# A change to a kernel

A Trainium2 kernel in Tile for eight cores. Each change is traced through the code before it is run; then its result is given, and at the end why.

## The inputs

From the reference program:

~~~python
kernel_name = 'mk_vit_tower_d1_tok_img768_r4_a71a41'
~~~

The reference program's inputs, by name, type and shape, before any split over the cores:

~~~text
x: bfloat16 [32, 3, 96, 96]
L0_tok_W: bfloat16 [192, 768]
L0_tok_b: bfloat16 [192]
L0_attn_ln1_w: bfloat16 [192]
L0_attn_ln1_b: bfloat16 [192]
L0_attn_ln2_w: bfloat16 [192]
L0_attn_ln2_b: bfloat16 [192]
L0_attn_decay: bfloat16 [192]
L0_attn_first: bfloat16 [192]
L0_attn_Wk_a: bfloat16 [192, 192]
L0_attn_Wv_a: bfloat16 [192, 192]
L0_attn_Wr_a: bfloat16 [192, 192]
L0_attn_Wo_a: bfloat16 [192, 192]
L0_attn_Wk_f: bfloat16 [768, 192]
L0_attn_Wv_f: bfloat16 [192, 768]
L0_attn_Wr_f: bfloat16 [192, 192]
L0_ffn_norm1_w: bfloat16 [192]
L0_ffn_norm1_b: bfloat16 [192]
L0_ffn_qkv_w: bfloat16 [576, 192]
L0_ffn_qkv_b: bfloat16 [576]
L0_ffn_proj_w: bfloat16 [192, 192]
L0_ffn_proj_b: bfloat16 [192]
L0_ffn_norm2_w: bfloat16 [192]
L0_ffn_norm2_b: bfloat16 [192]
L0_ffn_w_gate: bfloat16 [192, 8]
L0_ffn_W1: bfloat16 [8, 192, 768]
L0_ffn_b1: bfloat16 [8, 768]
L0_ffn_W2: bfloat16 [8, 768, 192]
L0_ffn_b2: bfloat16 [8, 192]
~~~

## The kernel

This version passes the check below. Parts that the changes do not touch are left out, as marked.

~~~python
from concourse import mybir
AL = mybir.AluOpType
AF = mybir.ActivationFunctionType
AX = mybir.AxisListType
f32 = mybir.dt.float32
bf = mybir.dt.bfloat16
u32 = mybir.dt.uint32
EPS = 1e-5
NEG = -1.0e38
T = 36
NT = 144
C = 192
E = 8
HID = 768
SG = 37
def input_shard_spec():
    return {"x": (("core_a", "core_b", "hbm"), None, None, None)}
def kernel(tc, ins, outs):
    nc = tc.nc
    out = outs[0]
    with (
        tc.sbuf_pool(name="sb", bufs=1) as sp,
        tc.sbuf_pool(name="sb5", bufs=5) as sp5,
        tc.psum_pool(name="ps", bufs=1) as pp,
    ):
        def sb(name, shape, dt=f32):
            return sp.tile(shape, dt, name=name, tag=name)
        def p1(name, dt=f32):
            n = 512 if dt == f32 else 1024
            return pp.tile([128, n], dt, name=name, tag="b", bufs=7)
        fin = sb("fin", [72, 2, C], bf)
        with tc.manual_schedule():
            compute(tc, ins, sb, sp5, pp, p1, fin)
        every = sb("every", [72, 8, 2 * C], bf)
        halves = [every[36 * t:36 * t + 36] for t in range(2)]
        with tc.collective(replica_groups=[list(range(8))], shared_outs=[every[:]], sems=2) as cc:
            for t in range(2):
                cc.remote_dma_broadcast_einops(halves[t], fin[:, t, :], remote_sem=cc.sems[t],
                                               repeat="R (a u) e -> S a R (u e)", sizes={"u": 2})
            for t in range(2):
                cc.wait_inc(cc.sems[t], 16, acquire=[halves[t]])
        outv = out.rearrange("(r b) n e -> r (b n e)", r=8).rearrange("r (t p f) -> t p r f", t=2, p=36)
        for t in range(2):
            (nc.sync, nc.scalar)[t].dma_start(out=outv[t], in_=halves[t])
def compute(tc, ins, sb, sp5, pp, p1, fin):
    nc = tc.nc
    V, S, G, PE = nc.vector, nc.scalar, nc.gpsimd, nc.tensor
    row = lambda n: ins[n].rearrange("(o e) -> o e", o=1)
    fl = lambda t: t[:].rearrange("p s t -> p (s t)")
    def seg(tile, o):
        return tile[:, o:o + 6 * SG].rearrange("p (s t) -> p s t", t=SG)[:, :, 0:T]
    def as6(ap):
        return ap.rearrange("p g (i t) -> p (g i) t", t=T)
    x = ins["x"]
    dsrc = sb("dsrc", [128, 512], bf)
    V.memset(dsrc[:, 0:256].bitcast(f32), 0.0)
    V.memset(dsrc[:, 256:512].bitcast(f32), 0.0)
    dps = pp.tile([128, 512], f32, name="dps", tag="dps", bufs=1)
    def warm(n, cols=512):
        for _ in range(n):
            PE.matmul(dps[:, 0:cols], dsrc[:, 0:128], dsrc[:, 0:cols], start=True, stop=True)
    wt = sb("wt", [96, 2, 1024], bf)
    V.memset(wt[:, :, 768:1024], 0.0)
    xt = sb("xt", [128, 24, 96], bf)
    ident = sb("ident", [128, 128], bf)
    ones = sb("ones", [128, 72], bf)
    tokb = sb("tokb", [1, C], bf)
    for h in range(2):
        (nc.sync, nc.scalar)[h].dma_start(out=wt[:, h, 0:768], in_=ins["L0_tok_W"][h * 96:h * 96 + 96, :])
    G.memset(ident[:], 0.0)
    G.affine_select(out=ident[:], in_=ident[:], compare_op=AL.not_equal, fill=1.0, base=0,
                    pattern=[[-1, 128]], channel_multiplier=1)
    A_, P_, Y_ = nc.scalar, nc.gpsimd, nc.sync
# ... lines 74 to 83 stand in the diff
    for i, n in enumerate(["L0_attn_ln1_w", "L0_attn_ln1_b", "L0_attn_decay", "L0_attn_first"]):
        nc.gpsimd.dma_start(out=vecA[i:i + 1, :], in_=row(n))
    kvr = sb("kvr", [96, 4, 2, C], bf)
    for i, n in enumerate(["L0_attn_Wk_a", "L0_attn_Wv_a", "L0_attn_Wr_a", "L0_attn_Wr_f"]):
        nc.sync.dma_start(out=kvr[:, i], in_=ins[n].rearrange("(h p) k -> p h k", p=96))
    won = sb("won", [96, 2, C], bf)
    nc.sync.dma_start(out=won[:], in_=ins["L0_attn_Wo_a"].rearrange("(h p) k -> p h k", p=96))
    wkf = sb("wkf", [128, 6, C], bf)
    nc.sync.dma_start(out=wkf[:], in_=ins["L0_attn_Wk_f"].rearrange("(m p) k -> p m k", p=128))
    wvf = sb("wvf", [96, 2, HID], bf)
    nc.sync.dma_start(out=wvf[:], in_=ins["L0_attn_Wv_f"].rearrange("(h p) k -> p h k", p=96))
    for i, n in enumerate(["L0_attn_ln2_w", "L0_attn_ln2_b", "L0_ffn_norm1_w", "L0_ffn_norm1_b",
                           "L0_ffn_norm2_w", "L0_ffn_norm2_b"]):
        nc.sync.dma_start(out=vecB[i:i + 1, :], in_=row(n))
    wqkv = sb("wqkv", [96, 6, C], bf)
    nc.sync.dma_start(out=wqkv[:], in_=ins["L0_ffn_qkv_w"].rearrange("(h p) k -> p h k", p=96))
    wpn = sb("wpn", [96, 2, C], bf)
    nc.sync.dma_start(out=wpn[:], in_=ins["L0_ffn_proj_w"].rearrange("(h p) k -> p h k", p=96))
    prow = sb("prow", [1, C], bf)
    wg = sb("wg", [96, 2, E], bf)
    b2 = sb("b2", [E, C], bf)
    w1 = sb("w1", [97, E, 2, HID], bf)
    w2 = sb("w2", [128, E, 6, C], bf)
    wqk = sb("wqk", [97, 2, 2, 12, 32], bf)
    wvT = sb("wvT", [97, 2, C], bf)
    nc.sync.dma_start(out=prow[:], in_=row("L0_ffn_proj_b"))
    nc.sync.dma_start(out=wg[:], in_=ins["L0_ffn_w_gate"].rearrange("(c p) e -> p c e", p=96))
    nc.sync.dma_start(out=b2[:], in_=ins["L0_ffn_b2"][:, :])
    nc.sync.dma_start(out=w1[96:97, :, 1, :], in_=ins["L0_ffn_b1"].rearrange("(o e) h -> o e h", o=1))
    cm05 = sb("cm05", [72, 2])
    V.memset(cm05[:], -0.5)
    wpad = sb("wpad", [128, 6 * SG + 2])
    kpad = sb("kpad", [128, 6 * SG + 2])
# ... lines 117 to 123 stand in the diff
    idf = sb("idf", [72, 72])
    wtT = [sb("wtT%d" % i, [128, 2, C], bf) for i in range(4)]
# ... lines 126 to 136 stand in the diff
        for q in range(2):
            for h in range(2):
                for s in range(2):
                    pw = 2 * i + q + 8 * s
                    PE.transpose(tp[64 * s:64 * s + 64, q * C + h * 96:q * C + h * 96 + 96],
                                 wt[:, h, pw:pw + 1009:16], ident[0:96, 0:96])
        o, src = wtT[i][:], tp[:, 0:2 * C].rearrange("p (q e) -> p q e", q=2)
        if i == 3:
            S.activation(o, src, AF.Copy)
        else:
            V.tensor_copy(o, src)
    xcopy(2)
    xcopy(3)
    V.memset(mpad[:], -1.0e30)
    V.memset(mwpad[:], -1.0e30)
    V.tensor_copy(idf[:], ident[0:72, 0:72])
    V.tensor_tensor(idr[:], ident[:, 0:64], ident[:, 64:128], AL.add)
    G.memset(wqk[:].rearrange("p a b c d -> p (a b c d)").bitcast(f32), 0.0)
    class Norm:
        def __init__(self, srcs, tag, double):
            self.srcs, self.tag, self.double = srcs, tag, double
            self.st = sb("st" + tag, [72, 2, 6])
            self.mv = sb("mv" + tag, [72, 2, 2])
            self.ve = sb("ve" + tag, [72, 2])
# ... lines 161 to 166 stand in the diff
            V.bn_aggr(self.mv[:, t, :], self.st[:, t, :])
        def power(self, t):
            if self.double:
                V.tensor_scalar(self.ve[:, t:t + 1], self.mv[:, t, 1:2], 1.0 + EPS, EPS * EPS, AL.mult, AL.add)
            else:
                V.tensor_scalar(self.ve[:, t:t + 1], self.mv[:, t, 1:2], EPS, None, AL.add)
            G.tensor_tensor(self.r[:, t:t + 1], self.ve[:, t:t + 1], cm05[:, t:t + 1], AL.pow)
        def plain(self):
            ve = sb("vp" + self.tag, [72, 2])
            r = sb("rp" + self.tag, [72, 2])
# ... lines 177 to 239 stand in the diff
    for g in range(3):
        for d in (0, 64):
            PE.transpose(vp[d:d + 64, 32 + g * 4:32 + g * 4 + 4], vecA[:, g * 64:g * 64 + 64], ident[0:4, 0:4])
    colsA = sb("colsA", [96, 2, 4])
    V.tensor_copy(colsA[:], vp[0:96, 0:8].rearrange("p (c v) -> p c v", c=2))
    wu = sb("wu", [128, 3, 2])
# ... lines 246 to 268 stand in the diff
    S.activation(seg(kpad, 1), as6(kps), AF.Copy)
    S.activation(seg(vpad, 1), as6(vps), AF.Copy)
    tr = sb("tr", [128, 216])
    S.activation(tr[:], rps.rearrange("p g n -> p (g n)"), AF.Tanh, scale=0.5)
    woT = sb("woT", [128, 3, C], bf)
    wkfT = sb("wkfT", [96, 2, HID], bf)
    wvfT = sb("wvfT", [128, 6, C], bf)
    wpT = sb("wpT", [96, 2, C], bf)
    wpp = sb("wpp", [96, 2, 2, 2, 3, 16], bf)
    def t_wo(ps):
        for g in range(3):
            for oh in range(2):
                for d in (0, 64):
                    PE.transpose(ps[d:d + 64, g * C + oh * 96:g * C + oh * 96 + 96], won[:, oh, g * 64:g * 64 + 64],
                                 ident[0:96, 0:96])
        S.activation(woT[:].rearrange("p g e -> p (g e)"), ps[:, 0:3 * C], AF.Copy, scale=0.5)
    def t_wkf(ps, c):
        for m in range(6):
            PE.transpose(ps[0:96, m * 128:m * 128 + 128], wkf[:, m, c * 96:c * 96 + 96], ident[:])
        S.activation(wkfT[:, c, :], ps[0:96, 0:HID], AF.Copy)
    def t_wvf(ps, hh):
        for mm in range(3):
            m = hh * 3 + mm
            for oh in range(2):
                PE.transpose(ps[:, mm * C + oh * 96:mm * C + oh * 96 + 96], wvf[:, oh, m * 128:m * 128 + 128],
                             ident[0:96, 0:96])
        S.activation(wvfT[:, hh * 3:hh * 3 + 3, :].rearrange("p m e -> p (m e)"), ps[:, 0:3 * C], AF.Copy, scale=0.5)
    def t_q(ps, i, o, dst, **kw):
        for c in range(2):
            for oh in range(2):
                PE.transpose(ps[0:96, o + c * C + oh * 96:o + c * C + oh * 96 + 96], wqkv[:, 2 * i + oh, c * 96:c * 96 + 96],
                             ident[0:96, 0:96])
        S.activation(dst, ps[0:96, o:o + 2 * C].rearrange("p (c h d) -> p c h d", c=2, d=16), AF.Copy)
    mf = sb("mf", [128, 6 * SG + 2])
    mb = sb("mb", [128, 6 * SG + 2])
    L = 6 * SG + 1
    V.tensor_tensor_scan(mf[:, 0:L], wpad[:, 0:L], kpad[:, 0:L], NEG, AL.add, AL.max)
# ... lines 306 to 314 stand in the diff
    V.tensor_tensor(seg(mpad, 1), m1[:], seg(mb, 2), AL.max)
    Mc = seg(mpad, 1)
    ea = [sb("ea%d" % i, [128, 6, T]) for i in range(5)]
    e1f = sb("e1f", [128, 6 * T])
    e1b = sb("e1b", [128, 6 * T])
    e2f = sb("e2f", [128, 6, T], bf)
    e2b = sb("e2b", [128, 6, T], bf)
    ec = sb("ec", [128, 6, T], bf)
    e2fv = sb("e2fv", [128, 6, T], bf)
    e2bv = sb("e2bv", [128, 6, T], bf)
    ecv = sb("ecv", [128, 6, T], bf)
    V.tensor_tensor(ea[2][:], seg(kpad, 0), Mc, AL.subtract)
    G.tensor_tensor(ea[3][:], seg(kpad, 2), Mc, AL.subtract)
    V.tensor_tensor(seg(mwpad, 1), Mc, wf6, AL.add)
    V.tensor_tensor(ea[0][:], seg(mwpad, 0), Mc, AL.subtract)
    V.tensor_tensor(ea[1][:], seg(mwpad, 2), Mc, AL.subtract)
    G.tensor_tensor(ea[4][:], kk[:], Mc, AL.subtract)
    S.activation(e2f[:], ea[2][:], AF.Exp)
    S.activation(e2b[:], ea[3][:], AF.Exp)
    S.activation(e1f[:], fl(ea[0]), AF.Exp)
    S.activation(e1b[:], fl(ea[1]), AF.Exp)
    S.activation(ec[:], ea[4][:], AF.Exp)
    G.tensor_tensor(e2bv[:], e2b[:], seg(vpad, 2), AL.mult)
    G.tensor_tensor(e2fv[:], e2f[:], seg(vpad, 0), AL.mult)
    G.tensor_tensor(ecv[:], ec[:], seg(vpad, 1), AL.mult)
    G.tensor_scalar(tr[:], tr[:], 1.0, None, AL.add)
    sc = [sb("sc%d" % i, [128, 6 * T], bf) for i in range(4)]
    V.tensor_tensor_scan(sc[0][:], e1f[:], fl(e2f), 0.0, AL.mult, AL.add)
    V.tensor_tensor_scan(sc[1][:, ::-1], e1b[:, ::-1], fl(e2b)[:, ::-1], 0.0, AL.mult, AL.add)
    V.tensor_tensor_scan(sc[2][:], e1f[:], fl(e2fv), 0.0, AL.mult, AL.add)
    V.tensor_tensor_scan(sc[3][:, ::-1], e1b[:, ::-1], fl(e2bv)[:, ::-1], 0.0, AL.mult, AL.add)
    t_wkf(p1("wkf1", bf), 1)
    t_wvf(p1("wvf0", bf), 0)
    ops = [p1("op0"), p1("op1")]
    for t in range(2):
        add72(ops[t], n0[:, t], True, False)
    warm(1)
    nd = p1("den")
    nn = p1("num")
    idm = lambda ps, a, i: PE.matmul(ps[:, 0:216], ident[:], a, start=(i == 0), stop=(i == 2))
    idm(nd, fl(ec), 0)
    idm(nd, sc[0][:], 1)
    warm(1)
    idm(nd, sc[1][:], 2)
    t_wvf(p1("wvf1", bf), 1)
    idm(nn, fl(ecv), 0)
    idm(nn, sc[2][:], 1)
    warm(1)
    idm(nn, sc[3][:], 2)
    nc_ = sb("nc_", [128, 216])
    S.activation(nc_[:], nn[:, 0:216], AF.Copy)
    ny = sb("ny", [128, 216])
    G.tensor_tensor(ny[:], tr[:], nc_[:], AL.mult)
    t_q(p1("wq", bf), 0, 0, wqk[0:96, :, 0, :, 0:16])
    t_q(p1("wk", bf), 1, 0, wqk[0:96, :, 1, :, 0:16])
    t_q(p1("wv", bf), 2, 0, wvT[0:96].rearrange("p c (h d) -> p c h d", d=16))
    vpB = p1("vpB", bf)
    for c in range(2):
        PE.transpose(vpB[0:96, c * 6:c * 6 + 6], vecB[:, c * 96:c * 96 + 96], ident[0:6, 0:6])
    colsB = sb("colsB", [96, 2, 6])
    S.activation(colsB[:], vpB[0:96, 0:12].rearrange("p (c v) -> p c v", c=2), AF.Copy)
    warm(3)
    rd = sb("rd", [128, 216])
    V.reciprocal(rd[:], nd[:, 0:216])
    yT = sb("yT", [128, 3, 72], bf)
    V.tensor_tensor(yT[:].rearrange("p g n -> p (g n)"), ny[:], rd[:], AL.mult)
    qb = ins["L0_ffn_qkv_b"]
    nc.sync.dma_start(out=wqk[96:97, 1].rearrange("p i h d -> p (i h) d")[:, :, 0:16],
                      in_=qb[0:2 * C].rearrange("(o h d) -> o h d", o=1, d=16))
    nc.sync.dma_start(out=wvT[96:97, 1, :], in_=qb[2 * C:3 * C].rearrange("(o e) -> o e", o=1))
    for e in range(0, E, 2):
        nc.sync.dma_start(out=w1[0:96, e:e + 2].rearrange("p e c h -> p (e c) h"),
                          in_=ins["L0_ffn_W1"][e:e + 2].rearrange("e (c p) h -> p (e c) h", p=96))
        nc.sync.dma_start(out=w2[:, e:e + 2].rearrange("p e k d -> p (e k) d"),
                          in_=ins["L0_ffn_W2"][e:e + 2].rearrange("e (k p) d -> p (e k) d", p=128))
    wpv = wpn[:].rearrange("p o (g j h d) -> p h j o g d", g=3, j=2, h=2)
    for hp in range(2):
        for jj in range(2):
            for o in range(2):
                G.tensor_copy(wpp[:, o, hp, jj], wpv[:, hp, jj, o])
    for pr in range(2):
        for g in range(3):
            PE.matmul(ops[pr][0:72, 0:C], yT[pr * 64:pr * 64 + 64, g, :], woT[pr * 64:pr * 64 + 64, g, :],
# ... lines 398 to 455 stand in the diff
    iot = sb("iot", [72, 4 * E])
# ... lines 457 to 562 stand in the diff
    hhs, hgs = [], []
    def up_proj(e, mid=None):
        hh = sp5.tile([128, 2, 432], bf, name="hh", tag="hh", bufs=5)
        for b in range(2):
            if b == 1 and mid:
                mid()
            up = p1("up")
            for k in range(3):
                kk_ = b * 3 + k
                for c in range(2):
                    PE.matmul(up[:, k * NT:k * NT + NT], w1[0:96 + c, e, c, kk_ * 128:kk_ * 128 + 128],
                              xn[0:96 + c, c, :], start=(c == 0), stop=(c == 1))
            S.activation(hh[:, b], up[:, 0:432], AF.Gelu)
        hhs.append(hh)
    hh0 = [(b, p1("up")) for b in range(2)]
    hhs.append(sp5.tile([128, 2, 432], bf, name="hh", tag="hh", bufs=5))
    for t in range(2):
        for b, up in hh0:
            for k in range(3):
                kk_ = b * 3 + k
                for c in range(2):
                    PE.matmul(up[:, k * NT + t * 72:k * NT + t * 72 + 72], w1[0:96 + c, 0, c, kk_ * 128:kk_ * 128 + 128],
                              xn[0:96 + c, c, t * 72:t * 72 + 72], start=(c == 0), stop=(c == 1))
            if b == 0:
                for c in range(2):
                    PE.matmul(lgv[:, t, :], xn[0:96, c, t * 72:t * 72 + 72], wg[:, c, :], start=(c == 0), stop=(c == 1))
    mx = sb("mx", [72, 2, 8])
    ix = sb("ix", [72, 2, 8], u32)
    lg = sb("lg", [72, 2, E])
    dd = sb("dd", [72, 2])
    th = sb("th", [72, 2])
    gg = sb("gg", [72, 2, 2])
    ixf = sb("ixf", [72, 2, 2])
    ga = sb("ga", [72, 2, 2, E])
    gate = sb("gate", [72, 2, E], bf)
    V.tensor_copy(lg[:], lgv)
    for t in range(2):
        V.max(mx[:, t, :], lg[:, t, :])
    for t in range(2):
        V.max_index(ix[:, t, :], mx[:, t, :], lg[:, t, :])
    V.tensor_tensor(dd[:], mx[:, :, 0], mx[:, :, 1], AL.subtract)
    S.activation(th[:], dd[:], AF.Tanh, scale=0.5)
    V.tensor_copy(ixf[:], ix[:, :, 0:2])
    V.tensor_tensor(ga[:], iot[:].rearrange("p (t k e) -> p t k e", t=2, k=2), ixf[:].unsqueeze(3).to_broadcast([72, 2, 2, E]),
                    AL.is_equal)
    V.tensor_scalar(gg[:, :, 0], th[:], 0.5, 0.5, AL.mult, AL.add)
    V.tensor_scalar(gg[:, :, 1], th[:], -0.5, 0.5, AL.mult, AL.add)
    V.tensor_tensor(ga[:], ga[:], gg[:].unsqueeze(3).to_broadcast([72, 2, 2, E]), AL.mult)
    V.tensor_tensor(gate[:], ga[:, :, 0], ga[:, :, 1], AL.add)
    gB = sb("gB", [128, E, NT], bf)
    def gates(e0, e1):
        gp = p1("gp")
        for e in range(e0, e1):
            for t in range(2):
                o0 = (e - e0) * NT + t * 72
                PE.matmul(gp[:, o0:o0 + 72], gate[:, t, e:e + 1].to_broadcast([72, 128]), ident[0:72, 0:72],
                          start=True, stop=True)
        V.tensor_copy(gB[:, e0:e1, :].rearrange("p e n -> p (e n)"), gp[:, 0:(e1 - e0) * NT])
    def scale_h(e):
        hg = sp5.tile([128, 6, NT], bf, name="hg", tag="hg", bufs=8)
        V.tensor_tensor(hg[:], hhs[e][:].rearrange("p b (k n) -> p (b k) n", n=NT),
                        gB[:, e, :].unsqueeze(1).to_broadcast([128, 6, NT]), AL.mult)
        hgs.append(hg)
    acc = []
    def down_a(e, last=False):
        if not acc:
            acc.extend([p1("acc0"), p1("acc1")])
        for k in range(6):
            PE.matmul(acc[0][:, 0:NT], w2[:, e, k, 0:128], hgs[e][:, k, :], start=(e == 0 and k == 0),
                      stop=(last and k == 5))
    def down_b():
        for e in range(E):
            for k in range(0, 6, 2):
                for d in range(2):
                    PE.matmul(acc[1][64 * d:64 * d + 64, 0:NT], w2[:, e, k + d, 128:C], hgs[e][:, k + d, :],
                              start=(e == 0 and k == 0 and d == 1), stop=(e == E - 1 and k == 4), skip_group_check=True)
    for h in hh0:
        S.activation(hhs[0][:, h[0]], h[1][:, 0:432], AF.Gelu)
    up_proj(1)
    up_proj(2, lambda: gates(0, 1))
# ... lines 643 to 652 left out
    gT = sb("gT", [E, NT], bf)
    tp = p1("tpg", bf)
    for t in range(2):
        PE.transpose(tp[0:E, t * 72:t * 72 + 72], gate[:, t, :], ident[0:72, 0:72])
    V.tensor_copy(gT[:], tp[0:E, 0:NT])
# ... lines 658 to 665 left out
    PE.matmul(acc[1][0:64, 0:NT], b2[:, 128:C], gT[:], start=True, stop=False, skip_group_check=True)
    PE.matmul(acc[0][:, 0:NT], b2[:, 0:128], gT[:], start=False, stop=False)
# ... lines 668 to 674 left out
    mo = sb("mo", [128, 2, NT], bf)
    S.activation(mo[:, 0], acc[0][:, 0:NT], AF.Copy)
    V.tensor_copy(mo[:, 1], acc[1][:, 0:NT])
    for h, w in ((0, 128), (1, 64)):
        for t in range(2):
            PE.matmul(pjs[t][0:72, h * 128:h * 128 + w], mo[:, h, t * 72:t * 72 + 72], (ident, idr)[h][:],
                      start=False, stop=True, skip_group_check=True)
    S.activation(fin[:, 0], pjh[0], AF.Copy)
    V.tensor_copy(fin[:, 1], pjh[1])
~~~

## The check

Each version is built for the chip and then run in the instruction-level simulator with its race detector on. The run must end, and the outputs must be finite and agree with the reference within bounds. A version can fail by a data race, a semaphore race, a deadlock, NaN or inf, wrong values, a read of memory that it has not written, or a refusal by the build. The simulator fills memory that was never written with NaN and refuses most reads of bytes that still belong to an earlier tile. Tile gives a tile its slot at its first write; tiles of one tag take their slots in the order in which the code first writes them, while other ready work may be reordered; a deadlock over slots is found when the kernel is built.

## Change 1, to the kernel above

~~~diff
--- before.py
+++ after.py
@@ -74,10 +74,13 @@
     xz = xt[32:64].rearrange("p (b a) w -> p b (a w)", b=4).bitcast(f32)
     for b in range(4):
         V.memset(xz[:, b], 0.0)
-    for n, (b, c) in enumerate((b, c) for b in range(4) for c in range(3)):
-        (A_, Y_, Y_, A_, Y_, Y_, Y_, P_, P_, P_, P_, Y_)[n].dma_start(
-            out=xt[16 * c:16 * c + 16, b * 6:b * 6 + 6, :], in_=x[b, c].rearrange("(h p) w -> p h w", p=16))
-    nc.gpsimd.dma_start(out=tokb[:], in_=row("L0_tok_b"))
+    for n, eng in ((1, Y_), (0, A_), (2, Y_), (3, A_), (4, Y_), (5, P_), (6, Y_), (-1, P_), (7, Y_), (8, P_), (11, Y_),
+                   (9, P_), (10, P_)):
+        b, c = divmod(n, 3)
+        if n < 0:
+            eng.dma_start(out=tokb[:], in_=row("L0_tok_b"))
+        else:
+            eng.dma_start(out=xt[16 * c:16 * c + 16, b * 6:b * 6 + 6, :], in_=x[b, c].rearrange("(h p) w -> p h w", p=16))
     V.memset(ones[:], 1.0)
     vecA = sb("vecA", [4, C], bf)
     vecB = sb("vecB", [6, C], bf)
@@ -117,7 +120,7 @@
     mpad = sb("mpad", [128, 6 * SG + 2])
     mwpad = sb("mwpad", [128, 6 * SG + 2])
     vpad = sb("vpad", [128, 6 * SG + 2], bf)
-    hT = [sb(f"hT{i}", [97, 2, NT], bf) for i in range(4)]
+    hT = [sb(f"hT{i}", [97, 2, 176 if i == 2 else NT], bf) for i in range(4)]
     V.memset(wpad[:], NEG)
     V.memset(kpad[:], NEG)
     idr = sb("idr", [128, 64], bf)
@@ -126,11 +129,13 @@
     xf = xt[:].rearrange("p a w -> p (a w)")
     def xcopy(b):
         V.tensor_copy(xf[64:128, b * 576:b * 576 + 568], xf[0:64, b * 576 + 8:b * 576 + 576])
+    hps = [p1("h0p0"), p1("h0p1")]
     warm(7)
     for i in range(4):
         if i == 2:
             warm(1)
-            warm(1, 256)
+            for t in range(2):
+                PE.matmul(hps[t][0:72, 0:C], ones[0:1, 0:72], tokb[:], start=True, stop=False)
             xcopy(0)
             xcopy(1)
         tp = p1("tp%d" % i, bf)
@@ -161,6 +166,7 @@
             self.r = sb("r" + tag, [72, 2])
             self.xm = sb("xm" + tag, [72, 2, C], bf)
             self.dg = sb("dg" + tag, [72, 2, 72], bf)
+            self.nm = sb("nm" + tag, [72, 2])
         def bn(self, t):
             V.bn_stats(self.st[:, t, :], self.srcs[t])
         def aggr(self, t):
@@ -177,63 +183,62 @@
             G.tensor_scalar(ve[:], self.mv[:, :, 1], EPS, None, AL.add)
             G.tensor_tensor(r[:], ve[:], cm05[:], AL.pow)
             return r
-        def stats(self):
-            self.bn(0)
-            self.bn(1)
-            self.aggr(0)
-            self.power(0)
-            self.aggr(1)
-            self.power(1)
-        def center(self, t):
-            V.tensor_scalar(self.xm[:, t, :], self.srcs[t], self.mv[:, t, 0:1], None, AL.subtract)
+        def front(self, t, eng):
+            self.aggr(t)
+            self.power(t)
+            self.center(t, eng)
+        def center(self, t, eng):
+            if eng is V:
+                V.tensor_scalar(self.xm[:, t, :], self.srcs[t], self.mv[:, t, 0:1], None, AL.subtract)
+            else:
+                S.activation(self.nm[:, t:t + 1], self.mv[:, t, 0:1], AF.Copy, scale=-1.0)
+                S.activation(self.xm[:, t, :], self.srcs[t], AF.Identity, bias=self.nm[:, t:t + 1])
         def diag(self, t):
             V.tensor_scalar(self.dg[:, t, :], ident[0:72, 0:72], self.r[:, t:t + 1], None, AL.mult)
         def out(self, dst, src, t, r):
             G.tensor_scalar(dst[:, t, :], src[:, t, :], self.mv[:, t, 0:1], r[:, t:t + 1], AL.subtract, AL.mult)
-    def to_hT(nrm, dst, cl, wi, mid, end):
-        for t in range(2):
-            nrm.center(t)
-            nrm.diag(t)
-            tz = p1("tz%d" % t)
-            for c in range(2):
-                PE.matmul(tz[0:96, c * 72:c * 72 + 72], nrm.xm[:, t, c * 96:c * 96 + 96], nrm.dg[:, t, :],
-                          start=True, stop=True)
-            for c in range(2):
-                o_, i_ = dst[0:96, c, t * 72:t * 72 + 72], tz[0:96, c * 72:c * 72 + 72]
-                w_, b_ = cl[:, c, wi:wi + 1], cl[:, c, wi + 1:wi + 2]
-                if t == 1 and c == 0:
-                    V.tensor_scalar(o_, i_, w_, b_, AL.mult, AL.add)
-                else:
-                    S.activation(o_, i_, AF.Identity, scale=w_, bias=b_)
-            (mid, end)[t]()
+    def turn(nrm, t):
+        tz = [p1("tz0")] * 2 if t == 0 else [p1("tz1"), p1("tz2")]
+        for c in range(2):
+            PE.matmul(tz[c][0:96, c * 72:c * 72 + 72], nrm.xm[:, t, c * 96:c * 96 + 96], nrm.dg[:, t, :],
+                      start=True, stop=True)
+        return tz
+    def affine(tz, t, dst, cl, wi):
+        for c in range(2):
+            o_, i_ = dst[0:96, c, t * 72:t * 72 + 72], tz[c][0:96, c * 72:c * 72 + 72]
+            w_, b_ = cl[:, c, wi:wi + 1], cl[:, c, wi + 1:wi + 2]
+            if t == 1 and c == 0:
+                V.tensor_scalar(o_, i_, w_, b_, AL.mult, AL.add)
+            else:
+                S.activation(o_, i_, AF.Identity, scale=w_, bias=b_)
     def add72(ps, src, start, stop):
         PE.matmul(ps[0:72, 0:C], idf[:] if src.dtype == f32 else ident[0:72, 0:72], src, start=start, stop=stop,
                   skip_group_check=True)
     h0 = sb("h0", [72, 2, C])
-    hps = [p1("h0p0"), p1("h0p1")]
-    for t in range(2):
-        hp_ = hps[t]
+    for t in range(2):
         for pw in range(8):
             lhs = xf[:, 1152 * t + pw:1152 * t + pw + 1137:16]
-            PE.matmul(hp_[0:72, 0:C], lhs, wtT[pw // 2][:, pw % 2, :], start=(pw == 0), stop=False)
-        PE.matmul(hp_[0:72, 0:C], ones[0:1, 0:72], tokb[:], start=False, stop=True)
-        S.activation(h0[:, t, :], hp_[0:72, 0:C], AF.Copy)
+            PE.matmul(hps[t][0:72, 0:C], lhs, wtT[pw // 2][:, pw % 2, :], start=False, stop=(pw == 7))
     N0 = Norm([h[0:72, 0:C] for h in hps], "0", True)
-    N0.bn(0)
-    N0.aggr(0)
-    N0.power(0)
-    N0.bn(1)
-    N0.aggr(1)
-    N0.power(1)
+    for t in range(2):
+        N0.bn(t)
+        N0.aggr(t)
+        N0.power(t)
+    N0.center(0, V)
+    N0.diag(0)
     kvrT = sb("kvrT", [96, 4, 2, C], bf)
-    for pair in range(2):
+    def t_kvr(pair):
         tp = p1("tpk", bf)
         for w in range(2):
             for c in range(2):
                 for oh in range(2):
                     o0 = (w * 2 + c) * C + oh * 96
                     PE.transpose(tp[0:96, o0:o0 + 96], kvr[:, pair * 2 + w, oh, c * 96:c * 96 + 96], ident[0:96, 0:96])
+        return tp
+    def e_kvr(tp, pair):
         S.activation(kvrT[:, pair * 2:pair * 2 + 2].rearrange("p w c e -> p (w c e)"), tp[0:96, 0:768], AF.Copy)
+    tk0 = t_kvr(0)
+    e_kvr(tk0, 0)
     vp = p1("vp", bf)
     for c in range(2):
         PE.transpose(vp[0:96, c * 4:c * 4 + 4], vecA[:, c * 96:c * 96 + 96], ident[0:4, 0:4])
@@ -246,23 +251,36 @@
     V.tensor_scalar(wu[:], vp[:, 32:44].rearrange("p (g v) -> p g v", g=3)[:, :, 2:4], 1.0 / T, None, AL.mult)
     wfl = sb("wfl", [128, 3, 72])
     ufl = sb("ufl", [128, 3, 72])
+    tz = turn(N0, 0)
+    affine(tz, 0, hT[0], colsA, 0)
+    tk1 = t_kvr(1)
+    N0.center(1, V)
+    N0.diag(1)
+    tz = turn(N0, 1)
+    affine(tz, 1, hT[0], colsA, 0)
+    del tz
+    warm(1)
     for g in range(3):
         G.tensor_scalar(ufl[:, g], dsrc[:, 0:72], wu[:, g, 1:2], None, AL.add)
-    warm(3)
-    to_hT(N0, hT[0], colsA, 0, lambda: warm(1), lambda: warm(1))
     G.memset(vpad[:], 0.0)
     r0 = N0.plain()
+    nmr = sb("nmr", [72, 2])
+    for t in range(2):
+        G.tensor_scalar(nmr[:, t:t + 1], N0.mv[:, t, 0:1], r0[:, t:t + 1], -1.0, AL.mult, AL.mult)
+    for t in range(2):
+        S.activation(h0[:, t, :], hps[t][0:72, 0:C], AF.Copy)
+    e_kvr(tk1, 1)
+    del tk0, tk1, hps
     n0 = sb("n0", [72, 2, C])
-    N0.out(n0, h0, 0, r0)
     for g in range(3):
         V.tensor_scalar(wfl[:, g], dsrc[:, 0:72], wu[:, g, 0:1], None, AL.add)
     wf6 = as6(wfl[:])
     V.tensor_copy(seg(wpad, 1), wf6)
     kvrp = [p1("kvr%d" % w)[:, 0:216].rearrange("p (g n) -> p g n", g=3) for w in range(3)]
-    for pr in range(2):
-        for w in range(3):
-            for g in range(3):
-                for c in range(2):
+    for w in range(3):
+        for g in range(3):
+            for c in range(2):
+                for pr in range(2):
                     PE.matmul(kvrp[w][pr * 64:pr * 64 + 64, g, :], kvrT[:, w, c, g * 64:g * 64 + 64],
                               hT[0][0:96, c, pr * 72:pr * 72 + 72], start=(c == 0), stop=(c == 1))
     kps, vps, rps = kvrp
@@ -306,9 +324,10 @@
     V.tensor_tensor_scan(mb[:, L - 1::-1], wpad[:, L - 1::-1], kpad[:, L - 1::-1], NEG, AL.add, AL.max)
     kk = sb("kk", [128, 6, T])
     G.tensor_tensor(kk[:], seg(kpad, 1), as6(ufl[:]), AL.add)
-    N0.out(n0, h0, 1, r0)
     t_wo(p1("wo", bf))
     t_wkf(p1("wkf0", bf), 0)
+    for t in range(2):
+        S.activation(n0[:, t], h0[:, t], AF.Identity, scale=r0[:, t:t + 1], bias=nmr[:, t:t + 1])
     warm(6)
     m1 = sb("m1", [128, 6, T])
     V.tensor_tensor(m1[:], seg(mf, 0), kk[:], AL.max)
@@ -398,58 +417,63 @@
                       start=False, stop=(g == 2), skip_group_check=True)
     oph = [o[0:72, 0:C] for o in ops]
     N1 = Norm(oph, "1", False)
-    N1.stats()
+    N1.bn(0)
+    N1.bn(1)
+    for t in range(2):
+        N1.front(t, S)
     wE = p1("wE", bf)
     for hp in range(2):
         for oh in range(2):
             PE.transpose(wE[0:96, hp * C + oh * 96:hp * C + oh * 96 + 96],
                          wpp[:, oh, hp].rearrange("p j g d -> p (j g d)"), ident[0:96, 0:96])
-    S.activation(wpT[:].rearrange("p h e -> p (h e)"), wE[0:96, 0:2 * C], AF.Copy)
     warm(4)
-    to_hT(N1, hT[1], colsB, 0, lambda: add72(ops[0], h0[:, 0], False, False), lambda: warm(1))
+    N1.diag(0)
+    tz = turn(N1, 0)
+    add72(ops[0], h0[:, 0], False, False)
+    affine(tz, 0, hT[1], colsB, 0)
+    N1.diag(1)
+    tz = turn(N1, 1)
+    warm(1)
+    affine(tz, 1, hT[1], colsB, 0)
     rl = sb("rl", [128, 2, 432], bf)
     kf = sb("kf", [128, 2, 432], bf)
     rs = sb("rs", [72, 2, C])
-    kfp = [p1("kfp0"), p1("kfp1")]
-    rfp = p1("rfp")
-    rfv = rfp[0:72, 0:2 * C].rearrange("p (t e) -> p t e", t=2)
-    for t in range(2):
-        for b in range(2):
-            for m in range(3):
-                mm = b * 3 + m
-                for c in range(2):
-                    PE.matmul(kfp[b][:, m * NT + t * 72:m * NT + t * 72 + 72], wkfT[:, c, mm * 128:mm * 128 + 128],
-                              hT[1][0:96, c, t * 72:t * 72 + 72], start=(c == 0), stop=(c == 1))
-    for b in range(2):
-        S.activation(rl[:, b], kfp[b][:, 0:432], AF.Relu)
-        V.tensor_tensor(kf[:, b], rl[:, b], rl[:, b], AL.mult)
-    for t in range(2):
+    for t in range(2):
+        kfp = p1("kfp%d" % t)
+        for mm in range(6):
+            for c in range(2):
+                PE.matmul(kfp[:, mm * 72:mm * 72 + 72], wkfT[:, c, mm * 128:mm * 128 + 128],
+                          hT[1][0:96, c, t * 72:t * 72 + 72], start=(c == 0), stop=(c == 1))
+        S.activation(rl[:, t], kfp[:, 0:432], AF.Relu)
+        V.tensor_tensor(kf[:, t], rl[:, t], rl[:, t], AL.mult)
+    for t in range(2):
+        rfp = p1("rfp")
         for c in range(2):
-            PE.matmul(rfv[:, t, :], hT[1][0:96, c, t * 72:t * 72 + 72], kvrT[:, 3, c, :], start=(c == 0), stop=(c == 1))
-    S.activation(rs[:], rfv, AF.Tanh, scale=0.5)
+            PE.matmul(rfp[0:72, 0:C], hT[1][0:96, c, t * 72:t * 72 + 72], kvrT[:, 3, c, :], start=(c == 0), stop=(c == 1))
+        S.activation(rs[:, t], rfp[0:72, 0:C], AF.Tanh, scale=0.5)
+    del kfp, rfp
     add72(ops[1], h0[:, 1], False, False)
     fvs = [p1("fvp0"), p1("fvp1")]
-    for b in range(2):
-        for t in range(2):
-            for m in range(3):
-                PE.matmul(fvs[t][0:72, 0:C], kf[:, b, m * NT + t * 72:m * NT + t * 72 + 72], wvfT[:, b * 3 + m, :],
-                          start=(b == 0 and m == 0), stop=(b == 1 and m == 2))
+    for t in range(2):
+        for mm in range(6):
+            PE.matmul(fvs[t][0:72, 0:C], kf[:, t, mm * 72:mm * 72 + 72], wvfT[:, mm, :], start=(mm == 0), stop=(mm == 5))
     mx_ = sb("mx_", [72, 2, C], bf)
     for t in range(2):
         V.scalar_tensor_tensor(mx_[:, t], rs[:, t], 1.0, fvs[t][0:72, 0:C], AL.add, AL.mult)
         add72(ops[t], mx_[:, t], False, True)
-    h3 = sb("h3", [72, 2, C])
-    for t in range(2):
-        S.activation(h3[:, t], oph[t], AF.Copy)
+    del fvs
+    S.activation(wpT[:].rearrange("p h e -> p (h e)"), wE[0:96, 0:2 * C], AF.Copy)
+    del wE
     warm(5)
     vv = sb("vv", [128, 4, 6, 17], bf)
     G.memset(vv[:], 1.0)
     PT = sb("PT", [128, 2, 460], bf)
     G.memset(PT[:, :, 432:460], 1.0)
-    qT = [sb("qT%d" % g, [128, 176], bf) for g in range(3)]
-    kT = [sb("kT%d" % g, [128, 176], bf) for g in range(3)]
+    qT = [sb("qT%d" % t, [128, 256], bf) for t in range(2)]
+    kT = [sb("kT%d" % t, [128, 256], bf) for t in range(2)]
     for a in qT + kT:
-        G.memset(a[:, NT:176], 0.0)
+        G.memset(a[:, 216:256], 0.0)
+    G.memset(hT[2][:, :, NT:176], 0.0)
     idx = sb("idx", [128, T, 12], bf)
     for i in (2, 3):
         G.memset(hT[i][96:97, 1, :], 1.0)
@@ -457,106 +481,141 @@
     G.iota(iot[:], pattern=[[0, 4], [1, E]], base=0, channel_multiplier=0, allow_small_or_imprecise_dtypes=True)
     G.tensor_copy(idx[:], idr[:, 0:T].unsqueeze(2).to_broadcast([128, T, 12]))
     N3 = Norm(oph, "3", True)
-    N3.stats()
-    to_hT(N3, hT[2], colsB, 2, lambda: warm(1), lambda: warm(1))
+    for t in range(2):
+        N3.bn(t)
+        N3.front(t, S)
+    h3 = sb("h3", [72, 2, C])
+    N3.diag(0)
+    tz = turn(N3, 0)
+    warm(1)
+    affine(tz, 0, hT[2], colsB, 2)
+    N3.diag(1)
+    tz = turn(N3, 1)
+    affine(tz, 1, hT[2], colsB, 2)
+    del tz
+    for t in range(2):
+        S.activation(h3[:, t], oph[t], AF.Copy)
+    del ops, oph
     r3 = N3.plain()
     n3 = sb("n3", [72, 2, C])
     for t in range(2):
         N3.out(n3, h3, t, r3)
-    qkp = [p1("qkp") for _ in range(6)]
-    for t in range(2):
-        for g in range(3):
-            for i in range(2):
+    for t in range(2):
+        for i in range(2):
+            ps = p1("qkp")
+            for g in range(3):
                 for c in range(2):
-                    PE.matmul(qkp[2 * g + i][:, t * 72:t * 72 + 72],
-                              wqk[0:96 + c, c, i, g * 4:g * 4 + 4, :].rearrange("p j d -> p (j d)"),
+                    PE.matmul(ps[:, g * 72:g * 72 + 72], wqk[0:96 + c, c, i, g * 4:g * 4 + 4, :].rearrange("p j d -> p (j d)"),
                               hT[2][0:96 + c, c, t * 72:t * 72 + 72], start=(c == 0), stop=(c == 1))
-    for g in range(3):
-        V.tensor_copy(qT[g][:, 0:NT], qkp[2 * g][:, 0:NT])
-        S.activation(kT[g][:, 0:NT], qkp[2 * g + 1][:, 0:NT], AF.Copy)
-    del qkp
+            if i == 0:
+                V.tensor_copy(qT[t][:, 0:216], ps[:, 0:216])
+            else:
+                S.activation(kT[t][:, 0:216], ps[:, 0:216], AF.Copy)
+    del ps
     nm = sb("nm", [128, 2, 12], bf)
     Bt = sb("Bt", [128, 2, T, 12], bf)
-    def scores(dst, jj, a, b, g, final):
-        for im in range(4):
+    def scores(dst, a, b, final):
+        for i in range(2):
+            for g in range(3):
+                for jj in range(2):
+                    for hp in range(2):
+                        j, blk, o_ = 2 * jj + hp, i * 6 + jj * 3 + g, g * 72 + i * T
+                        PE.matmul(dst[hp * 64:hp * 64 + 64, blk * T:blk * T + T],
+                                  a[32 * j:32 * j + 16, o_:o_ + 64], b[32 * j:32 * j + 16, o_:o_ + T],
+                                  start=(g == 0 and i == 0 and jj == 0), stop=(final and blk == 11),
+                                  skip_group_check=True, tile_position=(32 * j, 64 * hp))
+    sps, stp = [], []
+    for t in range(2):
+        sps.append(p1("sps%d" % t))
+        scores(sps[t], qT[t], kT[t], True)
+        stp.append(p1("stp%d" % t))
+        scores(stp[t], kT[t], qT[t], False)
+    for t in range(2):
+        vps_ = p1("vps")
+        vpv = vps_[:, 0:384].rearrange("p (i e) -> p i e", i=2)
+        for i in range(2):
             for hp in range(2):
-                j = 2 * jj + hp
-                blk = g * 4 + im
-                PE.matmul(dst[hp * 64:hp * 64 + 64, blk * T:blk * T + T],
-                          a[g][32 * j:32 * j + 16, im * T:im * T + 64],
-                          b[g][32 * j:32 * j + 16, im * T:im * T + T],
-                          start=(blk == 0), stop=(final and blk == 11), skip_group_check=True,
-                          tile_position=(32 * j, 64 * hp))
-    sps = [p1("sps0"), p1("sps1")]
-    for g in range(3):
-        for jj in range(2):
-            scores(sps[jj], jj, qT, kT, g, True)
-    stp = [p1("stp0"), p1("stp1")]
-    for jj in range(2):
-        for g in range(3):
-            scores(stp[jj], jj, kT, qT, g, False)
-    vps_ = p1("vps")
-    vpv = vps_[:, 0:384].rearrange("p (i e) -> p i e", i=4)
-    for im in range(4):
-        for hp in range(2):
-            for c in range(2):
-                rhs = wvT[0:96 + c, c, :].rearrange("p (g j h d) -> p h j g d", g=3, j=2, h=2)[:, hp]
-                PE.matmul(vpv[hp * 64:hp * 64 + T, im, :], hT[2][0:96 + c, c, im * T:im * T + T], rhs,
-                          start=(c == 0), stop=(c == 1))
-    for hp in range(2):
-        S.activation(vv[hp * 64:hp * 64 + T, :, :, 0:16],
-                     vpv[hp * 64:hp * 64 + T].rearrange("p i (b d) -> p i b d", d=16), AF.Copy)
+                for c in range(2):
+                    rhs = wvT[0:96 + c, c, :].rearrange("p (g j h d) -> p h j g d", g=3, j=2, h=2)[:, hp]
+                    o_ = (2 * t + i) * T
+                    PE.matmul(vpv[hp * 64:hp * 64 + 64, i, 0:96], hT[2][0:96 + c, c, o_:o_ + 64], rhs,
+                              start=(c == 0), stop=(c == 1))
+        S.activation(vv[:, 2 * t:2 * t + 2, :, 0:16], vpv[:, :, 0:96].rearrange("p i (b d) -> p i b d", d=16), AF.Copy)
+    del vps_, vpv
     pjs = [p1("pj0"), p1("pj1")]
     for t in range(2):
         add72(pjs[t], n3[:, t], True, False)
         PE.matmul(pjs[t][0:72, 0:C], ones[0:1, 0:72], prow[:], start=False, stop=False, skip_group_check=True)
-    warm(2)
-    for jj in range(2):
-        V.tensor_reduce(nm[:, jj, :], sps[jj][:, 0:432].rearrange("p (b k) -> p b k", k=T), AX.X, AL.max, negate=True)
-    for jj in range(2):
-        V.tensor_tensor(Bt[:, jj], idx[:], nm[:, jj, :].unsqueeze(1).to_broadcast([128, T, 12]), AL.mult)
+    for t in range(2):
+        V.tensor_reduce(nm[:, t, :], sps[t][:, 0:432].rearrange("p (b k) -> p b k", k=T), AX.X, AL.max, negate=True)
+        V.tensor_tensor(Bt[:, t], idx[:], nm[:, t, :].unsqueeze(1).to_broadcast([128, T, 12]), AL.mult)
         for hp in range(2):
-            PE.matmul(stp[jj][hp * 64:hp * 64 + 64, 0:432], ones[hp * 64:hp * 64 + T, 0:64],
-                      Bt[hp * 64:hp * 64 + T, jj].rearrange("p q b -> p b q"), start=False, stop=True,
+            PE.matmul(stp[t][hp * 64:hp * 64 + 64, 0:432], ones[hp * 64:hp * 64 + T, 0:64],
+                      Bt[hp * 64:hp * 64 + T, t].rearrange("p q b -> p b q"), start=False, stop=True,
                       skip_group_check=True, tile_position=(64 * hp, 64 * hp))
-        S.activation(PT[:, jj, 0:432], stp[jj][:, 0:432], AF.Exp, scale=0.25)
-    warm(1)
+        S.activation(PT[:, t, 0:432], stp[t][:, 0:432], AF.Exp, scale=0.25)
+    del sps, stp
     dmy = sb("dmy", [1, 1])
     S.activation(dmy[:], PT[0:1, 1, 0:1], AF.Gelu)
-    o = sb("o", [128, 4, 2, 3, 16], bf)
+    o = sb("o", [128, 4, 6, 16], bf)
     ro = sb("ro", [128, 2, 12])
-    for jj in range(2):
-        av = p1("av%d" % jj)
+    oT = sb("oT", [96, 2, 4, T], bf)
+    pjh = [p[0:72, 0:C] for p in pjs]
+    N4 = Norm(pjh, "4", False)
+    def weighted(t):
+        av = p1("av%d" % t)
         avv = av[:, 0:204].rearrange("p (b d) -> p b d", d=17)
         for blk in range(12):
-            g, im = divmod(blk, 4)
+            i, jg = divmod(blk, 6)
             for hp in range(2):
-                PE.matmul(avv[hp * 64:hp * 64 + 64, blk, :], PT[hp * 64:hp * 64 + T, jj, blk * T:blk * T + 64],
-                          vv[hp * 64:hp * 64 + T, im, jj * 3 + g, :], start=True, stop=True,
+                PE.matmul(avv[hp * 64:hp * 64 + 64, blk, :], PT[hp * 64:hp * 64 + T, t, blk * T:blk * T + 64],
+                          vv[hp * 64:hp * 64 + T, 2 * t + i, jg, :], start=True, stop=True,
                           tile_position=(64 * hp, 64 * hp))
-        V.reciprocal(ro[:, jj, :], avv[:, :, 16])
-        V.tensor_tensor(o[:, :, jj], avv[:, :, 0:16].rearrange("p (g i) d -> p i g d", g=3),
-                        ro[:, jj, :].rearrange("p (g i) -> p i g", g=3).unsqueeze(3).to_broadcast([128, 4, 3, 16]), AL.mult)
-    warm(3)
-    warm(1, 256)
-    oT = sb("oT", [96, 2, 4, T], bf)
-    tpo_ = p1("tpo2", bf)
-    for im in range(4):
-        PE.transpose(tpo_[0:96, im * 128:im * 128 + 128], o[:, im].rearrange("p j g d -> p (j g d)"), ident[:])
-    tov = tpo_[0:96, 0:512].rearrange("p (i h q) -> p h i q", i=4, h=2)
-    for hp in range(2):
-        V.tensor_copy(oT[:, hp], tov[:, hp, :, 0:T])
-    warm(2)
-    for t in range(2):
+        return avv
+    def divide(t, avv):
+        V.reciprocal(ro[:, t, :], avv[:, :, 16])
+        V.tensor_tensor(o[:, 2 * t:2 * t + 2].rearrange("p i b d -> p (i b) d"), avv[:, :, 0:16],
+                        ro[:, t, :].unsqueeze(2).to_broadcast([128, 12, 16]), AL.mult)
+    def o_turn(t):
+        tp = p1("tpo%d" % t, bf)
+        for i in range(2):
+            PE.transpose(tp[0:96, i * 128:i * 128 + 128], o[:, 2 * t + i].rearrange("p b d -> p (b d)"), ident[:])
+        return tp[0:96, 0:256].rearrange("p (i h q) -> p i h q", i=2, h=2)
+    def o_copy(t, tov):
+        V.tensor_copy(oT[:, :, 2 * t:2 * t + 2, :].rearrange("p h i q -> p i h q"), tov[:, :, :, 0:T])
+    def proj(t):
         for hp in range(2):
             PE.matmul(pjs[t][0:72, 0:C], oT[:, hp, 2 * t:2 * t + 2, :].rearrange("p i q -> p (i q)"), wpT[:, hp, :],
                       start=False, stop=(hp == 1), skip_group_check=True)
-    pjh = [p[0:72, 0:C] for p in pjs]
-    N4 = Norm(pjh, "4", False)
-    N4.stats()
-    warm(6)
-    to_hT(N4, hT[3], colsB, 4, lambda: add72(pjs[0], h3[:, 0], False, False),
-          lambda: add72(pjs[1], h3[:, 1], False, False))
+    av0 = weighted(0)
+    av1 = weighted(1)
+    divide(0, av0)
+    to0 = o_turn(0)
+    V.reciprocal(ro[:, 1, :], av1[:, :, 16])
+    o_copy(0, to0)
+    V.tensor_tensor(o[:, 2:4].rearrange("p i b d -> p (i b) d"), av1[:, :, 0:16],
+                    ro[:, 1, :].unsqueeze(2).to_broadcast([128, 12, 16]), AL.mult)
+    warm(1)
+    proj(0)
+    to1 = o_turn(1)
+    N4.bn(0)
+    o_copy(1, to1)
+    warm(1)
+    proj(1)
+    N4.front(0, S)
+    N4.bn(1)
+    N4.front(1, S)
+    del av0, av1, to0, to1
+    warm(5)
+    N4.diag(0)
+    tz = turn(N4, 0)
+    add72(pjs[0], h3[:, 0], False, False)
+    affine(tz, 0, hT[3], colsB, 4)
+    N4.diag(1)
+    tz = turn(N4, 1)
+    add72(pjs[1], h3[:, 1], False, False)
+    affine(tz, 1, hT[3], colsB, 4)
+    del tz
     xn = hT[3]
     lgp = p1("lgp")
     lgv = lgp[0:72, 0:16].rearrange("p (t e) -> p t e", t=2)
~~~

### Trace

1. Hunks in order.
 - x loads: the order and queues change, and `tokb` moves into the same loop.
 - `hT[2]` widens to 176 columns.
 - `hps` (two "b" banks) is opened early with the token bias.
 - Norm gains `nm`, `front` and `center(t, eng)`. `to_hT` splits into `turn`/`affine`, with tiles tz0, tz1, tz2.
 - h0, n0 and kvrT evacuations move. The `kvrp` loop is reordered.
 - `kfp`, `rfp`, `kf` become per t, and `wE` is evacuated later.
 - `qT`/`kT` become per t, [128, 256]. `scores`, `sps`, `stp`, `nm`, `Bt`, `PT`, `av`, `o` are re-indexed from jj to t; `vps_` and the copies to `oT` become per t.

2. x loads. The list holds n = 0..11 once each plus -1. `divmod(n, 3)` is computed for -1 too but not used there. `tokb` stays on P_, and every xt region keeps its writer, so the coverage is unchanged.

3. Early `hps`. Does `start=True` on the bias lose anything? `PE.matmul(hps[t][0:72, 0:C], ones[0:1, 0:72], tokb[:], start=True, stop=False)` clears that bank and sets bits for 192 columns. The eight later matmuls carry `start=False`, the last with `stop=(pw == 7)`. The intervening transposes go to tp2 and tp3, which are other banks. `ones` is memset before this point. The sum is the same.

4. Slots of tag "b", seven of them. First writes run tp0, tp1, h0p0, h0p1, tp2, tp3, tk0, vp, tz0, tk1, tz1, tz2.
 - At tz2 the tiles that must still be alive are h0p0, h0p1, tk1 and tz1. tp0..tp3, tk0, vp and tz0 all had their last reader earlier in the code.
 - In the middle: ops (2), wE, tz1, tz2, kfp0, and kfp1 makes seven at the most, since tz0 was read before. By the fvs pair, tz and kfp have been read.
 - In attention: sps0, stp0, sps1, stp1, two vps, pj0, then pj1 as the eighth. The first vps was copied by S before that. Every required release has its last reader earlier in the code, so no cycle is seen.

5. `turn`/`affine`. For t = 0 both c use tz0, at columns 0:72 and 72:144, each with one complete matmul. For t = 1, c = 0 is in tz1 (read by V) and c = 1 in tz2 (read by S), in separate banks. In `center` on S, `nm` is -mean and `AF.Identity` with that bias gives src - mean; a [72,1] pointer bias is legal. All agree with the former values.

6. n0. `nmr` is mean·r0·(-1), and S computes h0·r0 + nmr, which equals (h0 - mean)·r0. Both halves are written before `add72(ops[t], n0[:, t], True, False)`.

7. `kvrp` reorder. For each w and g: c = 0 pr 0 (partitions 0-63, start), c = 0 pr 1 (64-127, start), then c = 1 for both. Does the second start erase the first group? The Trainium skill's page on PSUM limits a first matmul's clearing to the 32-partition quadrants it writes; 0-63 and 64-127 share none. Closed.

8. Channel mix. `kfp` holds six blocks of 72, 432 columns. Each block finishes its c pair before the next start, so no open sum loses its bits. `kf[:, t, mm * 72...]` meets `wvfT[:, mm, :]`, in the same m order. The h0 additions to `ops` follow both `N1.front` calls, so N1 sees its old input. `wpT` is written before `proj`.

9. Bounds. `scores` reads `o_:o_ + 64` with largest o_ = 2·72 + 36 = 180, ending at 244 of 256. Columns 216:256 are zeroed. `hT[2]` is read to 108 + 64 = 172 of 176; columns 144:176 are zeroed and row 96 of c = 1 is set to 1. `PT` is read to 11·36 + 64 = 460, exactly its width. Nothing unwritten is read.

10. Head order. blk = i·6 + jj·3 + g in scores; `weighted` takes `i, jg = divmod(blk, 6)` and vv block jg, whose rhs is laid out j, g, d. `o` then flattens jj, g, d, matching `wpp`. Values agree. Starts in `scores`: only i = g = jj = 0 for each hp, one per partition half; later columns find clear bits. The flag logic holds.

11. Row tiles in `scores`. Which array rows write which bank? The new body issues j = 2·jj + hp with `tile_position=(32 * j, 64 * hp)` into one `dst`.
 - First trip, i = 0, g = 0: jj 0 hp 0 uses rows 0-31, partitions 0-63, columns 0:36. jj 0 hp 1 uses rows 32-63, partitions 64-127. jj 1 hp 0 uses rows 64-95, partitions 0-63, columns 108:144. jj 1 hp 1 uses rows 96-127, partitions 64-127.
 - So the first and third matmuls, from row tiles 0 and 64, both write quadrants 0 and 1 of the bank of `sps[t]`; the second and fourth both write quadrants 2 and 3.
 - Middle trip i = 0, g = 2: blocks 2 and 5, the same pairs. Last trip i = 1, g = 2: blocks 8 and 11, again the same. `stp[t]` repeats it.

12. Did the removed form do this? It called `scores(sps[jj], jj, ...)`: the bank for jj = 0 had row tile 0 on partitions 0-63 and 32 on 64-127; jj = 1 had 64 and 96 in another bank. Each bank × quadrant had a single row tile. The change removes that separation.

13. Does anything order the pairs? All are PE instructions, with no wait between them and no shared bytes (columns 0:36 against 108:144). The Trainium skill's page on the tensor engine says distinct row groups run concurrently, starting about 4 ns apart, while a matmul takes far longer. The PSUM page says different row tiles may not access one bank at once, that software must order them, and that in one bank × quadrant those of one tiling mode raise a collision. Tile gives two TensorE instructions queue order only, which is stated as insufficient across row tiles. No line closes this.

14. Other tiled matmuls. `weighted` and the `Bt` matmuls use (0,0) and (64,64), in separate quadrants. `vps_` uses row tile 0 for both halves. `ops[pr]` is one bank per 64-row half. These are clear.

15. Weighing. Slots, bounds, flags and layout all trace clean. The one fault is step 11, first met in `scores(sps[0], ...)`: concurrent PE writes from row tiles 0 and 64 to the same bank and quadrants. The printed lines do not settle whether the detector models two row tiles of one engine, which leaves room for a pass. The forecast is a PSUM bank conflict.

Verdict before the run: it fails with a data race (chance of passing: 36 in 100).

### Result

The version failed with a data race.

~~~text
concourse.bass_interp.WorkerRaceCondition: Worker process crashed during simulation: 1 (exit code 1), 2 (exit code 1), 3 (exit code 1), 4 (exit code 1), 5 (exit code 1), 6 (exit code 1), 7 (exit code 1), 8 (exit code 1)
Worker 1 raised bass_rust.PsumBankConflict: PSUM bank conflict (core 0): PE WRITE(sps0_786) and the earlier PE WRITE(sps0_786) both use PSUM bank 5, partitions 0-31, and nothing orders them: the earlier instruction is PE instruction #578 and engine PE is only synchronized with PE instructions through #552. PSUM collision: two Tensor Engine matmuls from different row tiles (stationary operands at SBUF partitions 0 and 64, tiling mode 32x64) write the same PSUM bank quadrant (partitions 0-63 and 0-63) without ordering. The PE array runs different row tiles of one tiling mode concurrently; on trn [cut]
Prior Instruction I-787 :  PE Matmult wait:S[Activation_88]>=50 out=[dt.float32@sps0_786_set:[[512, 64], [1, 36]]] in=[dt.bfloat16@kT0_696_set:[[256, 16], [1, 36]], dt.bfloat16@qT0_694_set:[[256, 16], [1, 64]]] start_tensor_calc=True stop_tensor_calc=False tile_size=(32, 64) tile_position=(0, 0) ldweights=False  layer=timed_kernel
Current Instruction I-789 :  PE Matmult out=[dt.float32@sps0_786_set+108:[[512, 64], [1, 36]]] in=[dt.bfloat16@kT0_696_set+16384:[[256, 16], [1, 36]], dt.bfloat16@qT0_694_set+16384:[[256, 16], [1, 64]]] start_tensor_calc=False stop_tensor_calc=False tile_size=(32, 64) tile_position=(64, 0) ldweights=False  layer=timed_kernel
Prior Instruction Traceback:
File "kernel.py", line 33, in kernel
compute(tc, ins, sb, sp5, pp, p1, fin)
File "kernel.py", line 530, in compute
scores(sps[t], qT[t], kT[t], True)
File "kernel.py", line 523, in scores
PE.matmul(dst[hp * 64:hp * 64 + 64, blk * T:blk * T + T],
Current I
~~~

## Trying a fix

Step 11 found it: PE #578, I-787, and I-789 both write sps0_786, bank 5, from row tiles 0 and 64; the +108 is block 3 at 36 columns. The reindexing `scores(sps[t], qT[t], kT[t], True)` joins both jj. A repair can return one bank per jj for `sps` and `stp`, with t selecting columns.

~~~diff
--- before.py
+++ after.py
@@ -515,20 +515,19 @@
     nm = sb("nm", [128, 2, 12], bf)
     Bt = sb("Bt", [128, 2, T, 12], bf)
-    def scores(dst, a, b, final):
+    def scores(dst, t, a, b, final):
         for i in range(2):
             for g in range(3):
                 for jj in range(2):
                     for hp in range(2):
-                        j, blk, o_ = 2 * jj + hp, i * 6 + jj * 3 + g, g * 72 + i * T
-                        PE.matmul(dst[hp * 64:hp * 64 + 64, blk * T:blk * T + T],
+                        j, blk, o_ = 2 * jj + hp, t * 6 + i * 3 + g, g * 72 + i * T
+                        PE.matmul(dst[jj][hp * 64:hp * 64 + 64, blk * T:blk * T + T],
                                   a[32 * j:32 * j + 16, o_:o_ + 64], b[32 * j:32 * j + 16, o_:o_ + T],
-                                  start=(g == 0 and i == 0 and jj == 0), stop=(final and blk == 11),
+                                  start=(blk == 0), stop=(final and blk == 11),
                                   skip_group_check=True, tile_position=(32 * j, 64 * hp))
-    sps, stp = [], []
-    for t in range(2):
-        sps.append(p1("sps%d" % t))
-        scores(sps[t], qT[t], kT[t], True)
-        stp.append(p1("stp%d" % t))
-        scores(stp[t], kT[t], qT[t], False)
+    sps = [p1("sps0"), p1("sps1")]
+    stp = [p1("stp0"), p1("stp1")]
+    for t in range(2):
+        scores(sps, t, qT[t], kT[t], True)
+        scores(stp, t, kT[t], qT[t], False)
     for t in range(2):
         vps_ = p1("vps")
@@ -548,11 +547,14 @@
         PE.matmul(pjs[t][0:72, 0:C], ones[0:1, 0:72], prow[:], start=False, stop=False, skip_group_check=True)
     for t in range(2):
-        V.tensor_reduce(nm[:, t, :], sps[t][:, 0:432].rearrange("p (b k) -> p b k", k=T), AX.X, AL.max, negate=True)
+        for jj in range(2):
+            V.tensor_reduce(nm[:, t, jj * 6:jj * 6 + 6],
+                            sps[jj][:, t * 216:t * 216 + 216].rearrange("p (b k) -> p b k", k=T), AX.X, AL.max, negate=True)
         V.tensor_tensor(Bt[:, t], idx[:], nm[:, t, :].unsqueeze(1).to_broadcast([128, T, 12]), AL.mult)
-        for hp in range(2):
-            PE.matmul(stp[t][hp * 64:hp * 64 + 64, 0:432], ones[hp * 64:hp * 64 + T, 0:64],
-                      Bt[hp * 64:hp * 64 + T, t].rearrange("p q b -> p b q"), start=False, stop=True,
-                      skip_group_check=True, tile_position=(64 * hp, 64 * hp))
-        S.activation(PT[:, t, 0:432], stp[t][:, 0:432], AF.Exp, scale=0.25)
+        for jj in range(2):
+            for hp in range(2):
+                PE.matmul(stp[jj][hp * 64:hp * 64 + 64, t * 216:t * 216 + 216], ones[hp * 64:hp * 64 + T, 0:64],
+                          Bt[hp * 64:hp * 64 + T, t, :, jj * 6:jj * 6 + 6].rearrange("p q b -> p b q"),
+                          start=False, stop=True, skip_group_check=True, tile_position=(64 * hp, 64 * hp))
+            S.activation(PT[:, t, jj * 216:jj * 216 + 216], stp[jj][:, t * 216:t * 216 + 216], AF.Exp, scale=0.25)
     del sps, stp
     dmy = sb("dmy", [1, 1])
@@ -568,6 +570,7 @@
         for blk in range(12):
             i, jg = divmod(blk, 6)
+            pb = (jg // 3 * 6 + i * 3 + jg % 3) * T
             for hp in range(2):
-                PE.matmul(avv[hp * 64:hp * 64 + 64, blk, :], PT[hp * 64:hp * 64 + T, t, blk * T:blk * T + 64],
+                PE.matmul(avv[hp * 64:hp * 64 + 64, blk, :], PT[hp * 64:hp * 64 + T, t, pb:pb + 64],
                           vv[hp * 64:hp * 64 + T, 2 * t + i, jg, :], start=True, stop=True,
                           tile_position=(64 * hp, 64 * hp))
~~~

Each bank and partition half now receives one row tile of the 32x64 mode. Only block 0 of t = 0 starts, so t = 1 leaves the earlier `stp` bits set and the `Bt` products still add. Four score banks remain four, and `PT` still ends at 460. The new block order is matched in `weighted`. Risks are a slip in that order, or a later fault, since the run stopped here. Chance of passing: 77 in 100.

The patched version passed the check.

The pass confirms the patched version as a whole; no hunk was run alone, and it was not run on a chip. The patch cures the fault: in each score bank and partition half, the score matmuls come from one row tile of the 32x64 mode. It gives up the per-t score banks, so the first reads of `t` = 0 follow the score matmuls of `t` = 1, and the `Bt` matmuls of `t` = 1 follow the `Exp` of `t` = 0 there. One bank per jj was not the only possible repair: a real wait between the row tiles would order them too.

## Why change 1 failed

The deciding rule stands on the Trainium skill's page on PSUM and in the message: matmuls from two different row tiles of one tiling mode may not write one bank and quadrant at the same time, and software must order them. Queue order does not.

Before the change, `scores(sps[jj], jj, ...)` gave each jj its own tile.

A chip would be harmed too (not run): that page reports error 1004, or silently wrong sums at 1 to 2 columns; these outputs have 36.

The trace in hindsight. The forecast was right, and by the real cause, in steps 11 to 13.

Step 4 holds for attention: pj1 is the eighth tile, and the first vps is copied before it. The version was built and reached the simulator, so the build found no deadlock over slots.

The result settles step 15's doubt: the detector does model two row tiles of one engine. Steps 5 to 10 are not settled by the failing run; the patched version's pass supports the parts it keeps, while the block order of `scores` and `PT` in step 10 was replaced.

To carry over. When a change regroups tiled matmuls over PSUM tiles, list for each bank and quadrant the tiling mode and row tile of every matmul that writes it; two different row tiles of one tiling mode need separate banks or quadrants, or a real wait or an explicit drain between them, since PE queue order is not enough.
